# A change to a kernel

A Trainium2 kernel in Tile. Each change is traced through the code before it is run; then its result is given, and at the end why.

## The inputs

From the reference program:

~~~python
kernel_name = 'mk_cond_resid_d1_seqx_r2_c37050'
_drawn_inputs = setup_inputs
def setup_inputs(seed: int=0):
    np.random.seed(seed)
    _w = jnp.asarray
    def _rec_inputs():
        import jax
        import jax.numpy as jnp
        _rk = jax.random.key(seed)
        x = 7.22e-05 + 1 * jax.random.normal(jax.random.fold_in(_rk, 1), (8, 512, 1024), jnp.float32)
        _lenS = 512 - jax.random.randint(jax.random.fold_in(_rk, 7), (8,), 0, max(1, 512 // 4) + 1, jnp.int32)
        _lenS2 = 512 - jax.random.randint(jax.random.fold_in(_rk, 8), (8,), 0, max(1, 512 // 4) + 1, jnp.int32)
        cond_2048 = jax.random.bernoulli(jax.random.fold_in(_rk, 11), 0.5063, (8, 1024)).astype(jnp.float32)
        return (x, cond_2048)
    x, cond_2048 = _rec_inputs()
    def _L0_cond_setup():
        import jax, jax.numpy as jnp
        import numpy as np
        NH = 8
        NEG = -1e+30
        key = jax.random.key(seed)
        k1, k2, k3, k4 = jax.random.split(key, 4)
        B, D, T = (4, 512, 1024)
        x = jax.random.normal(k1, (B, D, T), dtype=jnp.float32)
        mask = jax.random.randint(k2, (B, T), 0, 2).astype(jnp.float32)
        lim = float(np.sqrt(6.0 / (D + D)))
        Wq = jax.random.uniform(k3, (D, D), dtype=jnp.float32, minval=-lim, maxval=lim)
        Wo = jax.random.uniform(k4, (D, D), dtype=jnp.float32, minval=-lim, maxval=lim)
        return {'x': x, 'mask': mask, 'Wq': Wq, 'Wo': Wo}
    _L0_cond_all = _L0_cond_setup()
    _L0_cond_in = {k: v for k, v in _L0_cond_all.items() if k in ('Wq', 'Wo')}
    del _L0_cond_all
    return {'x': x, 'cond_2048': cond_2048, 'L0_cond_Wq': _L0_cond_in['Wq'], 'L0_cond_Wo': _L0_cond_in['Wo']}
def setup_inputs(seed=0):
    import zlib
    import numpy as np
    out = dict(_drawn_inputs(seed))
    spreads = {}
    factors = {}
    for name, (base, spread) in spreads.items():
        noise = np.random.default_rng([zlib.crc32(name.encode()), seed]).standard_normal(out[name].shape)
        drawn = base * np.exp(spread * noise) if base else spread * noise
        out[name] = jnp.asarray(drawn.astype(out[name].dtype))
    for name, factor in factors.items():
        out[name] = (out[name] * factor).astype(out[name].dtype)
    return out
~~~

## The kernel

This version passes the check below. Parts that the changes do not touch are left out, as marked.

~~~python
import math
from collections import deque
from contextlib import ExitStack
import concourse.bass as bass
import concourse.tile as tile
from concourse import mybir
from concourse.masks import make_identity
from concourse._compat import with_exitstack
F32 = mybir.dt.float32
I32 = mybir.dt.int32
AF = mybir.ActivationFunctionType
ALU = mybir.AluOpType
AX = mybir.AxisListType
PSUM = bass.MemoryType.PSUM
DRAM = bass.MemoryType.DRAM
NH = 8
NEG = -1e30
BIG = 3.0e38
Q = 32
NK = 576
TINY = 1e-26
@with_exitstack
def attention_of_all_tokens(ctx, tc, x, mask, out, ident, wqT, woT):
    nc = tc.nc
    B, D, T = x.shape
    P = 128
    DK = D // NH
    SCALE = 1.0 / math.sqrt(DK)
    ND = D // P
    NT = T // P
    NB = 512
    NN = T // NB
    G = NB // P
    A = P // Q
    sb = ctx.enter_context(tc.tile_pool(name="gsb", bufs=2))
    ps = ctx.enter_context(tc.tile_pool(name="gps", bufs=2, space=PSUM))
    dr = ctx.enter_context(tc.tile_pool(name="gdr", bufs=2, space=DRAM))
    def bank(name):
        return ps.tile([P, NB], F32, tag="t", name=name, bufs=4)
    xs, cqs, ncs, npens = {}, {}, {}, {}
    def load_batch(b):
        xs[b] = []
        for c in range(ND):
            xt = sb.tile([P, T], F32, tag="x", name=f"x_{b}_{c}", bufs=ND)
            nc.sync.dma_start(xt, x[b, c * P : (c + 1) * P, :])
            xs[b].append(xt)
    def load_mask(b):
        cq = sb.tile([P, NT], F32, tag="cq", name=f"cq_{b}")
        with nc.allow_non_contiguous_dma(reason="a column of the mask"):
            nc.sync.dma_start(cq, mask[b].rearrange("(t p) -> p t", p=P))
        n = sb.tile([P, NB], F32, tag="nc", name=f"nc_{b}")
# ... lines 52 to 57 left out
        npen = sb.tile([P, T], F32, tag="npen", name=f"npen_{b}")
# ... lines 59 to 62 left out
    def prep_tasks(b, pr):
        nm = f"{b}_{pr}"
        qT = sb.tile([P, T], F32, tag="qT", name=f"qT_{nm}", bufs=1)
        def project(n):
# ... lines 67 to 79 left out
            for h in range(2):
                rows = slice(h * DK, (h + 1) * DK)
                q2 = sb.tile([P, T], F32, tag="q2", name=f"q2_{nm}_{h}", bufs=3)
# ... lines 83 to 85 left out
                k2 = sb.tile([P, NB], F32, tag="k2", name=f"k2_{nm}_{h}", bufs=3)
                nc.gpsimd.tensor_tensor(k2, q2[:, 0:NB], ncs[b], ALU.mult)
                q2s[b, pr, h], k2s[b, pr, h] = q2, k2
        def values():
            v = sb.tile([P, T], F32, tag="v", name=f"v_{nm}", bufs=1)
            nc.vector.transpose(
                v.rearrange("p (j b) -> p b j", j=Q), qT.rearrange("p (b j) -> p b j", j=Q)
            )
            vds[b, pr] = dr.tile([P, T], F32, tag="vd", name=f"vd_{nm}", bufs=3)
            nc.sync.dma_start(vds[b, pr], v)
        return [lambda n=n: project(n) for n in range(NN)] + [values]
    vds = {}
    def spread(b, pr, h):
        if (b, pr) not in vds:
            return
        v4 = sb.tile([P, DK, T // Q], F32, tag="v4", name=f"v4_{b}_{pr}_{h}", bufs=2)
        for a in range(A):
            nc.sync.dma_start(
                v4[a * Q : (a + 1) * Q, :, :].rearrange("i (d j) b -> i d (j b)", d=2),
                vds[b, pr][h * DK : (h + 1) * DK, :].rearrange("(d i) n -> i d n", i=Q),
            )
        v4s[b, pr, h] = v4
    es, rs, sums, ris, tes, rbs, cTs, avs = {}, {}, {}, {}, {}, {}, {}, {}
    def scores(u):
        b, pr, h, c = u
        nm = "%d_%d_%d_%d" % u
        q2, k2 = q2s[b, pr, h], k2s[b, pr, h]
        s = ps.tile([P, T], F32, tag="s", name=f"s_{nm}")
        for r in range(2):
            at = (c * P + r * NB) % T
            nc.tensor.matmul(
                s[:, r * NB : (r + 1) * NB],
                q2[r * DK : (r + 1) * DK, at : at + P],
                k2[r * DK : (r + 1) * DK, :],
                start=True,
                stop=True,
            )
        if c == 0:
            sums[b, pr, h] = sb.tile([P, NT], F32, tag="sum", name=f"sum_{nm}")
            rs[b, pr, h] = sb.tile([P, T // Q, NT, Q], F32, tag="r", name=f"r_{nm}")
        e = sb.tile([P, T], F32, tag="e", name=f"e_{nm}", bufs=3)
        least = sb.tile([P, 1], F32, tag="least", name=f"least_{nm}", bufs=4)
        nc.vector.tensor_tensor_reduce(
            e, s, npens[b], cqs[b][:, c : c + 1], BIG, ALU.add, ALU.min, least
        )
        nc.scalar.activation(
            e, e, AF.Exp, bias=least, scale=-1.0, accum_out=sums[b, pr, h][:, c : c + 1]
        )
        es[u] = e
    def turn(u):
        b, pr, h, c = u
        nc.vector.transpose(
            rs[b, pr, h][:, :, c, :], es.pop(u).rearrange("p (b j) -> p b j", j=Q)
        )
    def invert(head):
        ris[head] = sb.tile([P, NT], F32, tag="ri", name="ri_%d_%d_%d" % head)
        nc.vector.reciprocal(ris[head], sums.pop(head))
    def shares(head):
# ... lines 144 to 148 left out
        rt = sb.tile([NT, P], F32, tag="rt", name=f"rt_{nm}")
        nc.scalar.copy(rt, pt[:NT, :P])
        row = dr.tile([NT, P], F32, tag="row", name=f"row_{nm}")
        nc.sync.dma_start(row, rt)
        if h == 0:
            rbs[b, pr] = sb.tile([P, T], F32, tag="rb", name=f"rb_{nm}", bufs=1)
# ... lines 155 to 158 left out
    def attend(head, part):
# ... lines 160 to 178 left out
        rows = slice(h * DK, (h + 1) * DK)
        if h == 0:
            tes[b, pr] = [
                sb.tile([P, NT, A, Q], F32, tag=f"te{m}", name=f"te{m}_{nm}", bufs=1)
                for m in range(2)
            ]
            cTs[b, pr] = [
                sb.tile([P, NB], F32, tag="cT", name=f"cT_{nm}_{n}", bufs=10) for n in range(NN)
# ... lines 187 to 206 left out
    def output(b, ec, n):
        nm = f"{b}_{ec}_{n}"
        cols = slice(n * NB, (n + 1) * NB)
        xr = sb.tile([P, NB], F32, tag="xr", name=f"xr_{nm}")
        nc.sync.dma_start(xr, x[b, ec * P : (ec + 1) * P, cols])
        po = bank(f"po_{nm}")
        for dc in range(ND):
            nc.tensor.matmul(
                po,
                woT[:, dc, ec * P : (ec + 1) * P],
                cTs[b, dc][n],
                start=(dc == 0),
                stop=(dc == ND - 1),
            )
        o = sb.tile([P, NB], F32, tag="o", name=f"o_{nm}")
        nc.scalar.copy(o, po)
        nc.gpsimd.tensor_tensor(o, o, xr, ALU.add)
        nc.scalar.dma_start(out[b, ec * P : (ec + 1) * P, cols], o)
# ... lines 225 to 227 left out
    with tc.manual_schedule():
# ... lines 229 to 235 left out
        for i in range(len(heads) + 1):
# ... lines 237 to 247 left out
            for s in range(NT // 2):
                for c in (2 * s, 2 * s + 1):
                    if head:
                        scores((*head, c))
                    if last:
                        turn(last)
                        if last[3] == NT - 1:
                            invert(last[:3])
                    last = (*head, c) if head else None
                if s in (1, 2) and before:
                    attend(before, s - 1)
                    if s == 2 and order.index(before[:2]) + 1 < len(order):
                        spread(*order[order.index(before[:2]) + 1], before[2])
                if s in (0, 3):
                    if preps:
                        preps.popleft()()
                    if outs and not (head and head[2] == 0):
                        outs.popleft()()
                if s == 0 and before:
                    shares(before)
        while outs:
            outs.popleft()()
def attention_of_kept_tokens(ctx, tc, x, mask, wq, wo, out, ident, wqT, woT, verdict, flag):
    nc = tc.nc
    B, D, T = x.shape
    P = 128
    DK = D // NH
    SCALE = 1.0 / math.sqrt(DK)
    ND = D // P
    NT = T // P
    NB = 512
    NN = T // NB
    G = NB // P
    A = P // Q
    NQ = 4
    KH = NK // 2
    sizes = [min(P, NK - c * P) for c in range(-(-NK // P))]
    NC = len(sizes)
    LAST = NC - 1
    assert sizes[LAST] == DK == P // 2
    W = NC * P
    sb = ctx.enter_context(tc.tile_pool(name="fsb", bufs=2))
    ps = ctx.enter_context(tc.tile_pool(name="fps", bufs=2, space=PSUM))
    dr = ctx.enter_context(tc.tile_pool(name="fdr", bufs=2, space=DRAM))
    keep = ctx.enter_context(tc.tile_pool(name="keep", bufs=1))
    count = keep.tile([P, NK], F32, name="count")
    quadrant = keep.tile([P, A], F32, name="quadrant")
    within = keep.tile([P, Q], F32, name="within")
    key = keep.tile([P, NC], F32, name="key")
    kept = keep.tile([P, B], F32, name="kept")
    origin = keep.tile([P, B, NT], I32, name="origin")
    placed = keep.tile([P, B, NT], F32, name="placed")
    block_origin = keep.tile([P, B, NT], I32, name="block_origin")
    pads = keep.tile([P, B, NC], F32, name="pads")
    pens = keep.tile([P, B, NC], F32, name="pens")
    low = keep.tile([P, 2, LAST], F32, name="low")
    lowest = keep.tile([P, DK], F32, name="lowest")
    sums = [keep.tile([P, 2, NC], F32, name=f"sums_{i}") for i in range(2)]
    ris = [keep.tile([P, Q], F32, name=f"ris_{i}") for i in range(2)]
    ranks = dr.tile([B * NT, P], F32, name="ranks", bufs=1)
    def bank(name):
        return ps.tile([P, NB], F32, tag="t", name=name, bufs=4)
    weights = {}
    xs, xbars, xmeans, xds, xins, xcs, valids, searches = {}, {}, {}, {}, {}, {}, {}, {}
    stores = [[], []]
    def load_batch(b, queue=None):
        features = x[b].rearrange("(p d) t -> d p t", d=ND)
        xs[b] = []
        for r in range(NN):
            xs[b].append(sb.tile([P, ND, NB], F32, tag="x", name=f"x_{b}_{r}", bufs=NN))
            for d in range(ND):
                (queue or nc.sync).dma_start(
                    xs[b][r][:, d, :], features[d][..., r * NB : (r + 1) * NB]
                )
    def queries_of(b):
        valid = sb.tile([P, NK], F32, tag="valid", name=f"valid_{b}")
        nc.gpsimd.tensor_scalar(valid, count, kept[:, b : b + 1], None, ALU.is_lt)
        part = sb.tile([P, KH], F32, tag="part", name=f"part_{b}")
        for r in range(2):
            rows = slice(r * DK, (r + 1) * DK)
            nc.gpsimd.tensor_copy(part[rows, :], valid[rows, r * KH : (r + 1) * KH])
        valids[b] = valid, part
    def turn_first(i):
        r, at = divmod(i * P, NB)
        pt = bank(f"xt_0_{i}")
        for d in range(ND):
            nc.tensor.transpose(pt[:, d * P : (d + 1) * P], xs[0][r][:, d, at : at + P], ident)
        if i == 0:
            xds[0] = dr.tile([T, D], F32, tag="xd", name="xd_0")
        tag = "oc" if i < NC else "xin"
        xt = sb.tile([P, D], F32, tag=tag, name=f"xt_0_{i}", bufs=NC)
        nc.scalar.copy(
            xt.rearrange("p (a d f) -> p a d f", a=A, d=ND),
            pt.rearrange("p (d a f) -> p a d f", d=ND, a=A),
        )
        nc.gpsimd.dma_start(xds[0][i * P : (i + 1) * P, :], xt)
    def mean_first():
        xbars[0] = sb.tile([P, ND, NN], F32, tag="xbar", name="xbar_0")
        for r in range(NN):
            nc.vector.tensor_reduce(xbars[0][:, :, r], xs[0][r], axis=AX.X, op=ALU.add)
    def turn(b, i):
        n = T // NQ
        r, at = divmod(i * n, NB)
        if i == 0:
            xds[b] = dr.tile([T, D], F32, tag="xd", name=f"xd_{b}")
        xt = sb.tile([P, n // Q, P], F32, tag="xt", name=f"xt_{b}_{i}", bufs=2)
        nc.vector.transpose(
            xt.rearrange("p k (d f) -> p k d f", d=ND),
            xs[b][r][:, :, at : at + n].rearrange("p d (k t) -> p k d t", t=Q),
        )
        def store():
            for a in range(A):
                to = xds[b][i * n : (i + 1) * n, a * P : (a + 1) * P]
                nc.sync.dma_start(
                    to.rearrange("(k t) c -> t k c", t=Q), xt[a * Q : (a + 1) * Q, :, :]
                )
        stores[1].append(store)
    def add_features(b, i):
        r, d = divmod(i, ND)
        if i == 0:
            xbars[b] = sb.tile([P, ND, NN], F32, tag="xbar", name=f"xbar_{b}")
        junk = sb.tile([P, NB], F32, tag="junka", name=f"junka_{b}_{i}", bufs=1)
        nc.scalar.activation(junk, xs[b][r][:, d, :], AF.Copy, accum_out=xbars[b][:, d, r : r + 1])
    def mean_of(b):
        total = sb.tile([P, ND], F32, tag="total", name=f"total_{b}")
        nc.vector.tensor_tensor(total, xbars[b][:, :, 0], xbars[b][:, :, 1], ALU.add)
        xmeans[b] = sb.tile([P, ND, A], F32, tag="mean", name=f"mean_{b}")
        nc.vector.tensor_tensor(
            xmeans[b],
            total.unsqueeze(2).to_broadcast([P, ND, A]),
            quadrant.unsqueeze(1).to_broadcast([P, ND, A]),
            ALU.mult,
        )
    def place_ranks(b):
        rank = sb.tile([P, T], F32, tag="rank", name=f"rank_{b}", bufs=1)
        found = sb.tile([P, NC], F32, tag="found", name=f"found_{b}")
        source = sb.tile([P, NC], I32, tag="source", name=f"source_{b}")
        searches[b] = rank, found, source
    def load_ranks(b, queue=None):
        place_ranks(b)
        (queue or nc.sync).dma_start(
            searches[b][0],
            ranks[b * NT : (b + 1) * NT, :].rearrange("c p -> (c p)").partition_broadcast(P),
        )
    def search(b, i):
        rank, found, source = searches[b]
        junk = sb.tile([P, T], F32, tag="junk", name=f"junk_{b}_{i}", bufs=1)
        col = slice(i, i + 1)
        n = T - i * P
        nc.vector.tensor_scalar(
            junk[:, :n], rank[:, i * P :], key[:, col], 0.0, ALU.is_le, ALU.add, accum_out=found[:, col]
        )
        nc.vector.tensor_scalar(
            source[:, col], found[:, col], float(i * P), float(T - 1), ALU.add, ALU.min
        )
    def gather(b, i):
        n = sizes[i]
        if i == 0:
            xins[b] = []
        xin = sb.tile([P, D], F32, tag="xin", name=f"xin_{b}_{i}", bufs=NC)
        nc.gpsimd.indirect_dma_start(
            out=xin[:n, :],
            out_offset=None,
            in_=xds[b],
            in_offset=bass.IndirectOffsetOnAxis(ap=searches[b][2][:n, i : i + 1], axis=0),
        )
        xins[b].append(xin)
# ... lines 415 to 427 left out
    def put_mean(b):
        xcs[b] = sb.tile([P, ND, NK], F32, tag="xc", name=f"xc_{b}", bufs=1)
        pm = bank(f"mean_{b}")
        for d in range(ND):
            nc.tensor.matmul(
                pm[d * Q : (d + 1) * Q, :A], within, xmeans[b][:, d, :], start=True, stop=True
            )
        nc.vector.tensor_scalar(xcs[b][:, :, NK - 1], pm[:, :A], 1.0 / T, None, ALU.mult)
    qTs, vs, tops, biases = {}, {}, {}, {}
    def project(pair, hf):
        b, pr = pair
        nm = f"{b}_{pr}"
        if hf == 0:
            qTs[pair] = sb.tile([P, W], F32, tag="qT", name=f"qT_{nm}", bufs=4)
        qT = qTs[pair]
        cols = slice(hf * KH, (hf + 1) * KH)
        pq = bank(f"pq_{nm}_{hf}")
        for d in range(ND):
            nc.tensor.matmul(
                pq[:, :KH],
                wqT[:, d, pr * P : (pr + 1) * P],
                xcs[b][:, d, cols],
                start=(d == 0),
                stop=(d == ND - 1),
            )
        nc.scalar.copy(qT[:, cols], pq[:, :KH])
        if hf == 1:
            nc.scalar.copy(qT[:, NK:W], pq[:, KH - DK : KH])
    def values(pair):
        nm = "%d_%d" % pair
        qT = qTs[pair]
        v = sb.tile([P, NC, P], F32, tag="v", name=f"v_{nm}", bufs=4)
        for at, n in ((0, LAST), (LAST, 1)):
            pt = bank(f"v_{nm}_{at}")
            for i in range(n):
                c = at + i
                nc.tensor.transpose(
                    pt[:, i * P : (i + 1) * P], qT[:, c * P : (c + 1) * P], ident
                )
            nc.scalar.copy(
                v[:, at : at + n, :], pt[:, : n * P].rearrange("p (c d) -> p c d", d=P)
            )
        vs[pair] = v
        sq = sb.tile([P, NC, P], F32, tag="sq", name=f"sq_{nm}", bufs=1)
        nc.scalar.activation(sq, v, AF.Square)
        lengths = sb.tile([P, 2 * NC], F32, tag="len", name=f"len_{nm}")
        nc.vector.tensor_reduce(
            lengths,
            sq.rearrange("p c (h d) -> p (c h) d", h=2),
            axis=AX.X,
            op=ALU.add,
        )
        tops[pair] = sb.tile([P, 1], F32, tag="top", name=f"top_{nm}")
        nc.vector.tensor_reduce(tops[pair], lengths, axis=AX.X, op=ALU.max)
    def bias_of(pair):
        b, pr = pair
        pt = bank(f"top_{b}_{pr}")
        nc.tensor.transpose(pt[:, :P], tops.pop(pair).to_broadcast([P, P]), ident)
        m = sb.tile([P, 1], F32, tag="m", name=f"m_{b}_{pr}")
        nc.vector.tensor_reduce(m, pt[:, :P], axis=AX.X, op=ALU.max)
        nc.vector.tensor_scalar(m, m, -SCALE, None, ALU.mult)
        biases[pair] = sb.tile([P, NC], F32, tag="bias", name=f"bias_{b}_{pr}")
        nc.vector.tensor_scalar(biases[pair], pens[:, b, :], m, None, ALU.add)
    es, rbs, cTs = {}, {}, {}
    def scores(pair, c):
        qT, nm = qTs[pair], "%d_%d_%d" % (*pair, c)
        heads = [slice(h * DK, (h + 1) * DK) for h in range(2)]
        keys = slice(c * P, c * P + sizes[c])
        if c < LAST:
            e = sb.tile([P, 2, 2, KH], F32, tag="e", name=f"e_{nm}", bufs=6)
        else:
            e = sb.tile([P, 1, 2, KH], F32, tag="el", name=f"el_{nm}")
            s = ps.tile([P, 2, NB], F32, tag="s", name=f"s_{nm}")
        for hf in range(2):
            queries = slice(hf * KH, (hf + 1) * KH)
            to = slice(0, P)
            if c < LAST:
                s = ps.tile([P, 2, NB], F32, tag="s", name=f"s_{nm}_{hf}")
            else:
                to = slice(hf * DK, (hf + 1) * DK)
            for h in range(2):
                nc.tensor.matmul(
                    s[to, h, :KH], qT[heads[h], keys], qT[heads[h], queries], start=True, stop=True
                )
            if c < LAST or hf == 1:
                nc.scalar.activation(
                    e[:, hf if c < LAST else 0, :, :],
                    s[:, :, :KH],
                    AF.Exp,
                    bias=biases[pair][:, c : c + 1],
                    scale=SCALE,
                )
        es[pair, c] = e
    def add_up(pair, c):
        b, pr = pair
        valid, part = valids[b]
        e = es[pair, c]
        for h in range(2):
            junk = sb.tile([P, T], F32, tag="junk", name=f"junk_{b}_{pr}_{c}_{h}", bufs=1)
# ... lines 527 to 537 left out
    def weigh(pair, av, c, hf):
        v, e = vs[pair], es[pair, c]
        for h in range(2):
            head = slice(h * DK, (h + 1) * DK)
            keys = slice(0, P) if c < LAST else slice(hf * DK, (hf + 1) * DK)
            nc.tensor.matmul(
                av[head, :KH],
                v[keys, c, head],
                e[keys, hf if c < LAST else 0, h, :],
                start=(c == 0),
                stop=(c == LAST),
            )
    def attend(pair):
        nm = "%d_%d" % pair
        av = [bank(f"av_{nm}_{hf}") for hf in range(2)]
        for c in range(NC):
            for hf in range(2):
                weigh(pair, av[hf], c, hf)
        cT = sb.tile([P, NK], F32, tag="cT", name=f"cT_{nm}", bufs=ND + 3)
        for hf in range(2):
            nc.scalar.copy(cT[:, hf * KH : (hf + 1) * KH], av[hf][:, :KH])
        cTs[pair] = cT
    def attend_last(pair):
        nm = "%d_%d" % pair
        inv = inverses(pair)
        cTs[pair] = sb.tile([P, NK], F32, tag="cT", name=f"cT_{nm}", bufs=ND + 3)
# ... lines 564 to 573 left out
    def spread(pair, inv):
        rb = rbs[pair] = sb.tile([P, W], F32, tag="rb", name="rb_%d_%d" % pair)
# ... lines 576 to 587 left out
    def inverses(pair):
        b, pr = pair
        acc, ri = sums[pr % 2], ris[pr % 2]
        for h in range(2):
            nc.vector.tensor_tensor(acc[:, h, :], acc[:, h, :], pads[:, b, :], ALU.add)
        nc.vector.tensor_tensor(low, low, acc[:, :, :LAST], ALU.min)
        nc.vector.tensor_scalar(acc[:, :, :LAST], acc[:, :, :LAST], TINY, None, ALU.max)
        inv = ri[:, : 2 * NC].rearrange("p (h c) -> p h c", h=2)
        nc.vector.reciprocal(inv[:, :, :LAST], acc[:, :, :LAST])
        nc.vector.tensor_copy(inv[:, :, LAST], acc[:, :, LAST])
        return inv
    def invert(pair):
# ... lines 600 to 602 left out
        rt = sb.tile([P, Q], F32, tag="rt", name=f"rt_{b}_{pr}")
        nc.vector.transpose(rt, ri)
        row = dr.tile([2, NC, A, Q], F32, tag="row", name=f"row_{b}_{pr}")
# ... lines 606 to 609 left out
        rb = sb.tile([P, W], F32, tag="rb", name=f"rb_{b}_{pr}")
        for h in range(2):
            nc.sync.dma_start(
                rb[h * DK : (h + 1) * DK, :],
                row[h].rearrange("c a j -> (c a j)").partition_broadcast(DK),
            )
        rbs[pair] = rb
    def sum_last(pair):
        rb = rbs[pair]
        end = rb[:, NK - DK : NK]
        nc.vector.tensor_tensor(end, end, rb[:, NK:W], ALU.add)
        nc.vector.tensor_tensor(lowest, lowest, end, ALU.min)
        nc.vector.tensor_scalar(end, end, TINY, None, ALU.max)
        nc.vector.reciprocal(end, end)
    def contexts(pair):
        sum_last(pair)
        cT, rb = cTs[pair], rbs.pop(pair)
        nc.vector.tensor_tensor(cT, cT, rb[:, :NK], ALU.mult)
        nc.vector.tensor_copy(cT[:, NK - 1 : NK], qTs.pop(pair)[:, NK - 1 : NK])
    ods, gs, xrs = {}, {}, {}
    places = [slice(DK + c * P, DK + (c + 1) * P) for c in range(LAST)] + [slice(0, DK)]
    def output(b, i):
        n = sizes[i]
        if i == 0:
            ods[b] = dr.tile([NK, D], F32, tag="od", name=f"od_{b}")
        po = bank(f"po_{b}_{i}")
        oc = sb.tile([P, D], F32, tag="oc", name=f"oc_{b}_{i}", bufs=NC)
        parts = 2 if i == LAST else 1
        w = D // parts
        for pr in range(ND):
            for k in range(parts):
                nc.tensor.matmul(
                    po[k * n : (k + 1) * n, :w],
                    cTs[b, pr][:, i * P : i * P + n],
                    woT[:, pr, k * w : (k + 1) * w],
                    start=(pr == 0),
                    stop=(pr == ND - 1),
                )
        nc.scalar.copy(oc[:, :w], po[:, :w])
        for k in range(parts):
            nc.gpsimd.dma_start(
                ods[b][places[i], k * w : (k + 1) * w], oc[k * n : (k + 1) * n, :w]
            )
    partials = {}
    def begin_output(b, i):
        n = sizes[i]
        po = bank(f"pa_{b}_{i}")
        for pr in range(ND - 1):
# ... lines 658 to 664 left out
        pa = sb.tile([P, D], F32, tag="xin", name=f"pa_{b}_{i}", bufs=NC)
        nc.scalar.copy(pa[:n, :], po[:n, :])
        partials[i] = pa
    def end_output(b, i):
        n = sizes[i]
        if i == 0:
            ods[b] = dr.tile([NK, D], F32, tag="od", name=f"od_{b}")
# ... lines 672 to 679 left out
        oc = sb.tile([P, D], F32, tag="oc", name=f"oc_{b}_{i}", bufs=NC)
        nc.vector.tensor_tensor(oc[:n, :], po[:n, :], partials[i][:n, :], ALU.add)
        nc.sync.dma_start(ods[b][places[i], :], oc[:n, :])
    BLOCKS = range(B - 1)
    def place_blocks():
        for a in range(A):
            for j in range(A):
                nc.vector.tensor_copy(
                    block_origin[a * Q : (a + 1) * Q, :, j::A],
                    placed[j * Q : (j + 1) * Q, :, a * (NT // A) : (a + 1) * (NT // A)],
                )
    def in_blocks(t):
        return t.rearrange("(k f) (a n) -> a f k n", f=Q, a=A)
    def load_rest(b):
        xr = sb.tile([P, D // Q, T // A], F32, tag="xr", name=f"xr_{b}", bufs=1)
        for a in range(A):
            nc.sync.dma_start(xr[a * Q : (a + 1) * Q, :, :], in_blocks(x[b])[a])
        xrs[b] = xr
    def finish_blocks(b, i):
        o = sb.tile([P, D // Q, Q], F32, tag="o", name=f"o_{b}_{i}", bufs=2)
        nc.vector.transpose(o.rearrange("p k t -> p (k t)"), gs[b, i])
        xr = xrs[b]
        to = xr[:, :, i * Q : (i + 1) * Q]
        nc.vector.tensor_tensor(to, o, to, ALU.add)
        n = NT if b + 2 < B else G
        if (i + 1) % n == 0:
            cols = slice((i + 1 - n) * Q, (i + 1) * Q)
            def store():
                for a in range(A):
                    nc.sync.dma_start(
                        in_blocks(out[b])[a][:, :, cols], xr[a * Q : (a + 1) * Q, :, cols]
                    )
            stores[0].append(store)
    def fetch_last(b):
        for i in range(NT):
            tag, bufs = ("xin", NC) if i < NC else ("g", NT)
            g = sb.tile([P, D], F32, tag=tag, name=f"g_{b}_{i}", bufs=bufs)
            rows = min(NK, DK + (i + 1) * P)
            nc.gpsimd.indirect_dma_start(
                out=g,
                out_offset=None,
                in_=ods[b][0:rows, :],
                in_offset=bass.IndirectOffsetOnAxis(ap=origin[:, b, i : i + 1], axis=0),
            )
            gs[b, i] = g
    def fetch(b):
        for i in range(NT):
            g = sb.tile([P, D], F32, tag="g", name=f"g_{b}_{i}", bufs=NT)
            nc.gpsimd.indirect_dma_start(
                out=g,
                out_offset=None,
                in_=ods[b],
                in_offset=bass.IndirectOffsetOnAxis(
                    ap=block_origin[:, b, i : i + 1], axis=0
                ),
            )
            gs[b, i] = g
    def finish_tokens(b, i):
        r, at = divmod(i * P, NB)
        xr = xs[b][r][:, :, at : at + P]
        pt = bank(f"o_{b}_{i}")
        for d in range(ND):
            nc.tensor.transpose(pt[:, d * P : (d + 1) * P], gs[b, i][:, d::ND], ident)
        nc.vector.tensor_tensor(xr, pt.rearrange("p (d t) -> p d t", d=ND), xr, ALU.add)
        nc.scalar.dma_start(
            out[b, :, i * P : (i + 1) * P].rearrange("(p d) t -> p d t", d=ND), xr
        )
    def issue_stores():
        for store in stores[1]:
            store()
        stores[1] = stores[0]
        stores[0] = []
# ... lines 752 to 782 left out
    def load_weights(w, nm, queue=None):
        ws = []
        for e in range(ND):
            t = sb.tile([P, D], F32, tag="g", name=f"{nm}_{e}", bufs=NT)
            (queue or nc.sync).dma_start(t, w[e * P : (e + 1) * P, :])
            ws.append(t)
        return ws
    def order_columns(w, nm):
        ws = []
        for e in range(ND):
            t = sb.tile([P, D], F32, tag="g", name=f"{nm}_in_order_{e}", bufs=NT)
            nc.scalar.copy(
                t.rearrange("p (a d f) -> p a d f", a=A, d=ND),
                w[e].rearrange("p (a f d) -> p a d f", a=A, d=ND),
            )
            ws.append(t)
        return ws
    def turn_weights(wT, nm, d):
        pt = bank(f"{nm}_t{d}")
        for e in range(ND):
            nc.tensor.transpose(
                pt[:, e * P : (e + 1) * P], weights[nm][e][:, d * P : (d + 1) * P], ident
            )
        nc.scalar.copy(wT[:, d, :], pt)
    def early():
        BC = B * NT
        mrow = keep.tile([BC, P], F32, name="mrow")
        nc.sync.dma_start(mrow, mask.rearrange("b (c p) -> (b c) p", p=P))
        load_batch(0)
        make_identity(nc, ident)
        ones = keep.tile([P, P], F32, name="ones")
        nc.gpsimd.memset(ones, 1.0)
        upto = keep.tile([P, P], F32, name="upto")
        before = keep.tile([BC, B, NT], F32, name="before")
        same = keep.tile([BC, B], F32, name="same")
        def where(t, src, pattern, op, base, mult):
            nc.gpsimd.affine_select(
                t, src, pattern=pattern, compare_op=op, fill=0.0, base=base, channel_multiplier=mult
            )
        where(upto, ones, [[1, P]], ALU.is_ge, 0, -1)
        where(same, ones[:BC, :B], [[-NT, B]], ALU.is_ge, 0, 1)
        where(same, same, [[NT, B]], ALU.is_ge, NT - 1, -1)
        nc.gpsimd.tensor_copy(before, same.unsqueeze(2).to_broadcast([BC, B, NT]))
        where(before, before, [[NT, B], [1, NT]], ALU.is_gt, 0, -1)
        nc.gpsimd.iota(
            key, pattern=[[P, NC]], base=0, channel_multiplier=1, allow_small_or_imprecise_dtypes=True
        )
        nc.gpsimd.iota(
            count,
            pattern=[[1, NK]],
            base=0,
            channel_multiplier=0,
            allow_small_or_imprecise_dtypes=True,
        )
        for ri in ris:
            nc.gpsimd.memset(ri, 1.0)
        nc.vector.tensor_reduce(
            quadrant, ident.rearrange("p (a f) -> p a f", a=A), axis=AX.X, op=ALU.add
        )
        nc.vector.tensor_reduce(
            within, ident.rearrange("p (a f) -> p f a", a=A), axis=AX.X, op=ALU.add
        )
        totals = keep.tile([BC, 2], F32, name="totals")
        spread = keep.tile([BC, 2, P], F32, name="spread")
        odd = keep.tile([BC, P], F32, name="odd")
        nc.vector.tensor_reduce(totals[:, 0:1], mrow, axis=AX.X, op=ALU.add)
        nc.vector.tensor_tensor(odd, mrow, mrow, ALU.mult)
        nc.vector.tensor_tensor(odd, odd, mrow, ALU.not_equal)
        nc.vector.tensor_reduce(totals[:, 1:2], odd, axis=AX.X, op=ALU.add)
        nc.vector.tensor_copy(spread, totals.unsqueeze(2).to_broadcast([BC, 2, P]))
        pt = bank("mcol_t")
        nc.tensor.transpose(pt[:, :BC], mrow, ident[:BC, :BC])
        mcol = keep.tile([P, BC], F32, name="mcol")
        nc.scalar.copy(mcol, pt[:, :BC])
        pr = bank("rank_t")
        nc.tensor.matmul(pr[:BC, :P], mcol, upto, start=True, stop=False)
        nc.tensor.matmul(
            pr[:BC, :P], before.rearrange("p b c -> p (b c)"), spread[:, 0, :], start=False, stop=True
        )
        pk = bank("kept_t")
        nc.tensor.matmul(pk[:, 0:B], spread[:, 0, :], same, start=True, stop=True)
        nc.tensor.matmul(pk[:, B : B + 1], spread[:, 1, :], ones[:BC, 0:1], start=True, stop=True)
        rank = keep.tile([BC, P], F32, name="rank_row")
        nc.scalar.copy(rank, pr[:BC, :P])
        nc.gpsimd.dma_start(ranks, rank)
        place_ranks(0)
        for r in range(NN):
            pt = bank(f"rank_{r}")
            for i in range(G):
                chunk = r * G + i
                nc.tensor.matmul(
                    pt[:, i * P : (i + 1) * P],
                    ident[:BC, chunk : chunk + 1].to_broadcast([BC, P]),
                    rank,
                    start=True,
                    stop=True,
                )
            nc.scalar.copy(searches[0][0][:, r * NB : (r + 1) * NB], pt)
            if r == 0:
                for i in range(NT):
                    turn_first(i)
        nc.vector.tensor_scalar(key[DK:P, LAST:NC], key[DK:P, LAST:NC], float(-DK), None, ALU.add)
        nc.vector.tensor_copy(kept, pk[:, 0:B])
        most = keep.tile([P, 2], F32, name="most")
        nc.vector.tensor_scalar(most[:, 1:2], pk[:, B : B + 1], float(T), None, ALU.mult)
        nc.vector.tensor_reduce(most[:, 0:1], kept, axis=AX.X, op=ALU.max)
        nc.vector.tensor_tensor(most[:, 0:1], most[:, 0:1], most[:, 1:2], ALU.add)
        nc.vector.tensor_scalar(verdict, most[:, 0:1], float(2 * T), None, ALU.min)
        home = keep.tile([BC, P], F32, name="home")
        nc.vector.tensor_scalar(home, rank, float(-NK), None, ALU.add)
        nc.vector.tensor_tensor(home, home, mrow, ALU.mult)
        nc.vector.tensor_scalar(home, home, float(NK - 1 + DK), None, ALU.add)
        wrap = keep.tile([BC, P], F32, name="wrap")
        nc.vector.tensor_scalar(wrap, home, float(NK), float(-NK), ALU.is_ge, ALU.mult)
        nc.vector.tensor_tensor(home, home, wrap, ALU.add)
        nc.vector.memset(low, 1.0)
        nc.vector.memset(lowest, 1.0)
        nc.vector.memset(flag, 1)
        for b in range(B):
            nc.vector.tensor_scalar(pads[:, b, :], key, kept[:, b : b + 1], None, ALU.is_ge)
        nc.vector.tensor_scalar(pens, pads, NEG, None, ALU.mult)
        mean_first()
        for i in range(NC):
            search(0, i)
        pt = bank("home_t")
        nc.tensor.transpose(pt[:, :BC], home, ident[:BC, :BC])
        nc.vector.tensor_copy(placed, pt[:, :BC].rearrange("p (b c) -> p b c", c=NT))
        nc.vector.tensor_copy(origin, placed)
    def late():
        weights["wq"] = order_columns(load_weights(wq, "wq"), "wq")
        mean_of(0)
        for i in range(NC):
            gather(0, i)
        queries_of(0)
        load_batch(1, nc.gpsimd)
        load_ranks(1, nc.gpsimd)
        put_mean(0)
        for i in range(NC):
            collect(0, i)
            if i < ND:
                turn_weights(wqT, "wq", i)
        weights["wo"] = load_weights(wo, "wo", nc.gpsimd)
        for hf in range(2):
            project(pairs[0], hf)
# ... lines 927 to 929 left out
        TURN = [(0, 2), (0, 4), (1, 0), (1, 1)]
        SEARCH = {(1, 0): (0, 1), (1, 1): (2,), (1, 2): (3,), (1, 3): (4,)}
        LATER = {(1, 1): (0,), (1, 2): (1,), (1, 3): (2, 3), (1, 4): (4,)}
        FINISH = {
# ... lines 934 to 941 left out
        FINISH_LAST = {(3, 1): (0, 1), (3, 2): (2, 3), (3, 3): (4,)}
        for p, pair in enumerate(pairs):
# ... lines 944 to 946 left out
            for c in range(NC):
# ... lines 948 to 956 left out
                if p + 1 == len(pairs):
                    if c == 1:
                        spread(before, inv)
                        contexts(before)
                elif c == (4, 2, 3, 4)[pr] and before:
                    contexts(before)
                if (p, c) in ((2, 3), (len(pairs) - 2, 1)):
                    bias_of(pairs[p + 1])
                if b + 1 < B:
                    if (pr, c) in TURN:
                        turn(b + 1, TURN.index((pr, c)))
                    if pr < 2 and pr * NC + c < NN * ND:
                        add_features(b + 1, pr * NC + c)
                    if pr == 1 and c == 3:
                        mean_of(b + 1)
                    for i in (SEARCH if b else LATER).get((pr, c), ()):
                        search(b + 1, i)
                    if pr == 0 and c == 1:
                        queries_of(b + 1)
                    if pr == 1 and c == (3 if b else LAST):
                        for i in range(NC):
                            gather(b + 1, i)
                if pr == 3 and c == 0 and b + 2 < B:
                    load_batch(b + 2)
                    load_ranks(b + 2)
                if pr == 1 and c == 2 and b > 0:
                    load_rest(b - 1)
                if pr == 2 and c == 0 and b > 0:
                    fetch(b - 1)
                if p == 2 and c == 2:
                    place_blocks()
                for i in (FINISH if b + 1 < B or pr == 0 else FINISH_LAST).get((pr, c), ()):
                    of = b - 2 if pr == 0 else b - 1
                    if of in BLOCKS:
                        finish_blocks(of, i)
                for task in todo[c]:
                    task()
                issue_stores()
            if p + 1 < len(pairs):
                attend(pair)
        last = pairs[-1]
        add_up(last, LAST)
        attend_last(last)
        for i in (0, LAST, *range(1, LAST)):
            end_output(B - 1, i)
        for i in range(5, NT):
            finish_blocks(B - 2, i)
        issue_stores()
        worst = sb.tile([P, 2], F32, tag="worst", name="worst")
        nc.vector.tensor_reduce(
            worst[:, 0:1], low.rearrange("p h c -> p (h c)"), axis=AX.X, op=ALU.min
        )
        nc.vector.tensor_reduce(worst[:, 1:2], lowest, axis=AX.X, op=ALU.min)
        nc.vector.tensor_tensor(worst[:, 0:1], worst[:, 0:1], worst[:, 1:2], ALU.min)
        pt = bank("worst_t")
        nc.tensor.transpose(pt[:1, :P], worst[:, 0:1], ident)
        one = sb.tile([1, 1], F32, tag="one", name="one")
# ... lines 1014 to 1022 left out
def turn_all_weights(ctx, tc, weights, ident):
    nc = tc.nc
    P, ND, D = weights[0][1].shape
    sb = ctx.enter_context(tc.tile_pool(name="wsb", bufs=2 * ND))
    ps = ctx.enter_context(tc.tile_pool(name="wps", bufs=2, space=PSUM))
    for k, (w, wT) in enumerate(weights):
        rows = []
        for e in range(ND):
            t = sb.tile([P, D], F32, tag="w", name=f"w_{k}_{e}")
            nc.sync.dma_start(t, w[e * P : (e + 1) * P, :])
            rows.append(t)
        for d in range(ND):
            pt = ps.tile([P, D], F32, tag="wt", name=f"wt_{k}_{d}")
            for e in range(ND):
                nc.tensor.transpose(
                    pt[:, e * P : (e + 1) * P], rows[e][:, d * P : (d + 1) * P], ident
                )
            nc.scalar.copy(wT[:, d, :], pt)
# ... lines 1041 to 1049 left out
):
    nc = tc.nc
    B, D, T = x.shape
    P = 128
    ND = D // P
    const = ctx.enter_context(tc.tile_pool(name="const", bufs=1))
    ident = const.tile([P, P], F32, name="ident")
    wqT = const.tile([P, ND, D], F32, name="wqT")
    woT = const.tile([P, ND, D], F32, name="woT")
    verdict = const.tile([P, 1], I32, name="verdict")
    flag = const.tile([1, 1], I32, name="flag")
    with ExitStack() as pools:
        early, late = attention_of_kept_tokens(
            pools, tc, x, mask, wq, wo, out, ident, wqT, woT, verdict, flag
        )
        with tc.manual_schedule():
            early()
        fit = nc.values_load(verdict[0:1, 0:1], min_val=0, max_val=2 * T)
        with tc.If(fit < NK):
            with tc.manual_schedule():
                late()
    again = nc.values_load(flag[0:1, 0:1], min_val=0, max_val=1)
    with tc.If(again > 0):
        turn_all_weights(tc, [(wq, wqT), (wo, woT)], ident)
        attention_of_all_tokens(tc, x, mask, out, ident, wqT, woT)
_INS = ['x', 'cond_2048', 'L0_cond_Wq', 'L0_cond_Wo']
_OUTS = [((8, 512, 1024), 'float32')]
def kernel(**inputs):
    import numpy as _np
    import concourse.bacc as _bacc
    import concourse.tile as _tile
    from concourse import mybir as _mybir
    from concourse.bass_utils import run_bass_kernel_spmd as _run
    nc = _bacc.Bacc("TRN2", target_bir_lowering=False, num_devices=1)
    arrays, args = {}, []
    for name in _INS:
        a = _np.ascontiguousarray(inputs[name])
        arrays[f"in_{name}_dram"] = a
        args.append(nc.dram_tensor(f"in_{name}_dram", a.shape, _mybir.dt.from_np(a.dtype), kind="ExternalInput").ap())
    for i, (shape, dtype) in enumerate(_OUTS):
        dt = _mybir.dt.from_np(_np.dtype(dtype))
        args.append(nc.dram_tensor(f"out_{i}_dram", shape, dt, kind="ExternalOutput").ap())
    with _tile.TileContext(nc) as tc:
        kernel_body(tc, *args)
    r = _run(nc, [arrays], core_ids=[0])
    got = tuple(r.results[0][f"out_{i}_dram"] for i in range(len(_OUTS)))
    return got[0]
~~~

## The check

Each version is built for the chip and then run in the instruction-level simulator with its race detector on. The run must end, and the outputs must be finite and agree with the reference within bounds. A version can fail by a data race, a semaphore race, a deadlock, NaN or inf, wrong values, a read of memory that it has not written, or a refusal by the build. The simulator fills memory that was never written with NaN and refuses most reads of bytes that still belong to an earlier tile. Tile gives a tile its slot at its first write; tiles of one tag take their slots in the order in which the code first writes them, while other ready work may be reordered; a deadlock over slots is found when the kernel is built.

## Change 1, to the kernel above

~~~diff
--- before.py
+++ after.py
@@ -17,7 +17,8 @@
 NEG = -1e30
 BIG = 3.0e38
 Q = 32
-NK = 576
+SHORT = 544
+LONG = 576
 TINY = 1e-26
 @with_exitstack
 def attention_of_all_tokens(ctx, tc, x, mask, out, ident, wqT, woT):
@@ -280,17 +281,24 @@
     G = NB // P
     A = P // Q
     NQ = 4
-    KH = NK // 2
-    sizes = [min(P, NK - c * P) for c in range(-(-NK // P))]
-    NC = len(sizes)
+    NC = -(-LONG // P)
     LAST = NC - 1
-    assert sizes[LAST] == DK == P // 2
+    LP = LAST * P
     W = NC * P
+    assert LP < SHORT < LONG == LP + DK and DK == P // 2
+    NK = KH = END = 0
+    sizes, places = [], []
+    def fit_to(n):
+        nonlocal NK, KH, END
+        NK, KH, END = n, n // 2, n - LP
+        assert DK % END == 0
+        sizes[:] = [P] * LAST + [END]
+        places[:] = [slice(END + c * P, END + (c + 1) * P) for c in range(LAST)] + [slice(0, END)]
     sb = ctx.enter_context(tc.tile_pool(name="fsb", bufs=2))
     ps = ctx.enter_context(tc.tile_pool(name="fps", bufs=2, space=PSUM))
     dr = ctx.enter_context(tc.tile_pool(name="fdr", bufs=2, space=DRAM))
     keep = ctx.enter_context(tc.tile_pool(name="keep", bufs=1))
-    count = keep.tile([P, NK], F32, name="count")
+    count = keep.tile([P, LONG], F32, name="count")
     quadrant = keep.tile([P, A], F32, name="quadrant")
     within = keep.tile([P, Q], F32, name="within")
     key = keep.tile([P, NC], F32, name="key")
@@ -304,6 +312,8 @@
     lowest = keep.tile([P, DK], F32, name="lowest")
     sums = [keep.tile([P, 2, NC], F32, name=f"sums_{i}") for i in range(2)]
     ris = [keep.tile([P, Q], F32, name=f"ris_{i}") for i in range(2)]
+    homes = [keep.tile([B * NT, P], F32, name=f"home_{i}") for i in range(2)]
+    seen = {}
     ranks = dr.tile([B * NT, P], F32, name="ranks", bufs=1)
     def bank(name):
         return ps.tile([P, NB], F32, tag="t", name=name, bufs=4)
@@ -321,7 +331,7 @@
                 )
     def queries_of(b):
         valid = sb.tile([P, NK], F32, tag="valid", name=f"valid_{b}")
-        nc.gpsimd.tensor_scalar(valid, count, kept[:, b : b + 1], None, ALU.is_lt)
+        nc.gpsimd.tensor_scalar(valid, count[:, :NK], kept[:, b : b + 1], None, ALU.is_lt)
         part = sb.tile([P, KH], F32, tag="part", name=f"part_{b}")
         for r in range(2):
             rows = slice(r * DK, (r + 1) * DK)
@@ -333,7 +343,7 @@
         for d in range(ND):
             nc.tensor.transpose(pt[:, d * P : (d + 1) * P], xs[0][r][:, d, at : at + P], ident)
         if i == 0:
-            xds[0] = dr.tile([T, D], F32, tag="xd", name="xd_0")
+            xds[0] = dr.tile([T, D], F32, tag="xd_0", name="xd_0", bufs=1)
         tag = "oc" if i < NC else "xin"
         xt = sb.tile([P, D], F32, tag=tag, name=f"xt_0_{i}", bufs=NC)
         nc.scalar.copy(
@@ -342,7 +352,7 @@
         )
         nc.gpsimd.dma_start(xds[0][i * P : (i + 1) * P, :], xt)
     def mean_first():
-        xbars[0] = sb.tile([P, ND, NN], F32, tag="xbar", name="xbar_0")
+        xbars[0] = keep.tile([P, ND, NN], F32, name="xbar_0")
         for r in range(NN):
             nc.vector.tensor_reduce(xbars[0][:, :, r], xs[0][r], axis=AX.X, op=ALU.add)
     def turn(b, i):
@@ -381,7 +391,10 @@
     def place_ranks(b):
         rank = sb.tile([P, T], F32, tag="rank", name=f"rank_{b}", bufs=1)
         found = sb.tile([P, NC], F32, tag="found", name=f"found_{b}")
-        source = sb.tile([P, NC], I32, tag="source", name=f"source_{b}")
+        if b:
+            source = sb.tile([P, NC], I32, tag="source", name=f"source_{b}")
+        else:
+            source = keep.tile([P, NC], I32, name="source_0")
         searches[b] = rank, found, source
     def load_ranks(b, queue=None):
         place_ranks(b)
@@ -452,7 +465,10 @@
             )
         nc.scalar.copy(qT[:, cols], pq[:, :KH])
         if hf == 1:
-            nc.scalar.copy(qT[:, NK:W], pq[:, KH - DK : KH])
+            nc.scalar.copy(
+                qT[:, NK:W].rearrange("p (r k) -> p r k", k=END),
+                pq[:, KH - END : KH].unsqueeze(1).to_broadcast([P, (W - NK) // END, END]),
+            )
     def values(pair):
         nm = "%d_%d" % pair
         qT = qTs[pair]
@@ -492,7 +508,7 @@
     def scores(pair, c):
         qT, nm = qTs[pair], "%d_%d_%d" % (*pair, c)
         heads = [slice(h * DK, (h + 1) * DK) for h in range(2)]
-        keys = slice(c * P, c * P + sizes[c])
+        keys = slice(c * P, c * P + (P if c < LAST else DK))
         if c < LAST:
             e = sb.tile([P, 2, 2, KH], F32, tag="e", name=f"e_{nm}", bufs=6)
         else:
@@ -616,8 +632,8 @@
         rbs[pair] = rb
     def sum_last(pair):
         rb = rbs[pair]
-        end = rb[:, NK - DK : NK]
-        nc.vector.tensor_tensor(end, end, rb[:, NK:W], ALU.add)
+        end = rb[:, LP : LP + DK]
+        nc.vector.tensor_tensor(end, end, rb[:, LP + DK : W], ALU.add)
         nc.vector.tensor_tensor(lowest, lowest, end, ALU.min)
         nc.vector.tensor_scalar(end, end, TINY, None, ALU.max)
         nc.vector.reciprocal(end, end)
@@ -627,7 +643,6 @@
         nc.vector.tensor_tensor(cT, cT, rb[:, :NK], ALU.mult)
         nc.vector.tensor_copy(cT[:, NK - 1 : NK], qTs.pop(pair)[:, NK - 1 : NK])
     ods, gs, xrs = {}, {}, {}
-    places = [slice(DK + c * P, DK + (c + 1) * P) for c in range(LAST)] + [slice(0, DK)]
     def output(b, i):
         n = sizes[i]
         if i == 0:
@@ -714,7 +729,7 @@
         for i in range(NT):
             tag, bufs = ("xin", NC) if i < NC else ("g", NT)
             g = sb.tile([P, D], F32, tag=tag, name=f"g_{b}_{i}", bufs=bufs)
-            rows = min(NK, DK + (i + 1) * P)
+            rows = min(NK, END + (i + 1) * P)
             nc.gpsimd.indirect_dma_start(
                 out=g,
                 out_offset=None,
@@ -829,7 +844,7 @@
         )
         nc.gpsimd.iota(
             count,
-            pattern=[[1, NK]],
+            pattern=[[1, LONG]],
             base=0,
             channel_multiplier=0,
             allow_small_or_imprecise_dtypes=True,
@@ -865,6 +880,7 @@
         rank = keep.tile([BC, P], F32, name="rank_row")
         nc.scalar.copy(rank, pr[:BC, :P])
         nc.gpsimd.dma_start(ranks, rank)
+        seen["mrow"], seen["rank"] = mrow, rank
         place_ranks(0)
         for r in range(NN):
             pt = bank(f"rank_{r}")
@@ -888,13 +904,6 @@
         nc.vector.tensor_reduce(most[:, 0:1], kept, axis=AX.X, op=ALU.max)
         nc.vector.tensor_tensor(most[:, 0:1], most[:, 0:1], most[:, 1:2], ALU.add)
         nc.vector.tensor_scalar(verdict, most[:, 0:1], float(2 * T), None, ALU.min)
-        home = keep.tile([BC, P], F32, name="home")
-        nc.vector.tensor_scalar(home, rank, float(-NK), None, ALU.add)
-        nc.vector.tensor_tensor(home, home, mrow, ALU.mult)
-        nc.vector.tensor_scalar(home, home, float(NK - 1 + DK), None, ALU.add)
-        wrap = keep.tile([BC, P], F32, name="wrap")
-        nc.vector.tensor_scalar(wrap, home, float(NK), float(-NK), ALU.is_ge, ALU.mult)
-        nc.vector.tensor_tensor(home, home, wrap, ALU.add)
         nc.vector.memset(low, 1.0)
         nc.vector.memset(lowest, 1.0)
         nc.vector.memset(flag, 1)
@@ -904,11 +913,21 @@
         mean_first()
         for i in range(NC):
             search(0, i)
+    def place_all():
+        BC = B * NT
+        mrow, rank = seen["mrow"], seen["rank"]
+        home, wrap = homes
+        nc.vector.tensor_scalar(home, rank, float(-NK), None, ALU.add)
+        nc.vector.tensor_tensor(home, home, mrow, ALU.mult)
+        nc.vector.tensor_scalar(home, home, float(NK - 1 + END), None, ALU.add)
+        nc.vector.tensor_scalar(wrap, home, float(NK), float(-NK), ALU.is_ge, ALU.mult)
+        nc.vector.tensor_tensor(home, home, wrap, ALU.add)
         pt = bank("home_t")
         nc.tensor.transpose(pt[:, :BC], home, ident[:BC, :BC])
         nc.vector.tensor_copy(placed, pt[:, :BC].rearrange("p (b c) -> p b c", c=NT))
         nc.vector.tensor_copy(origin, placed)
-    def late():
+    def late(n):
+        fit_to(n)
         weights["wq"] = order_columns(load_weights(wq, "wq"), "wq")
         mean_of(0)
         for i in range(NC):
@@ -983,6 +1002,8 @@
                     load_rest(b - 1)
                 if pr == 2 and c == 0 and b > 0:
                     fetch(b - 1)
+                if p == 1 and c == 4:
+                    place_all()
                 if p == 2 and c == 2:
                     place_blocks()
                 for i in (FINISH if b + 1 < B or pr == 0 else FINISH_LAST).get((pr, c), ()):
@@ -1065,9 +1086,13 @@
         with tc.manual_schedule():
             early()
         fit = nc.values_load(verdict[0:1, 0:1], min_val=0, max_val=2 * T)
-        with tc.If(fit < NK):
+        with tc.If(fit < SHORT) as short:
             with tc.manual_schedule():
-                late()
+                late(SHORT)
+        with short.Else():
+            with tc.If(fit < LONG):
+                with tc.manual_schedule():
+                    late(LONG)
     again = nc.values_load(flag[0:1, 0:1], min_val=0, max_val=1)
     with tc.If(again > 0):
         turn_all_weights(tc, [(wq, wqT), (wo, woT)], ident)
~~~

### Trace

1. The diff, hunk by hunk.
 - Constants: `NK` becomes `SHORT` = 544 and `LONG` = 576.
 - `fit_to(n)` sets NK, KH, END and refills `sizes` and `places`. NC = 5, LAST = 4, LP = 512, W = 640.
 - `count` has LONG columns, and `queries_of` slices it.
 - `homes` and `seen` are added to hold rank data for later.
 - `xds[0]` gets its own DRAM tag. `xbars[0]` and `source_0` move to `keep`.
 - `project` fills `qT[:, NK:W]` with repeats of the last END columns.
 - `scores` uses DK keys in the last chunk.
 - `sum_last` uses LP and DK. `places` moves out of its old spot, and `fetch_last` uses END.
 - The home computation moves from `early` to `place_all`, called at p == 1, c == 4.
 - `late(n)` is traced twice, under an If and its Else.

2. State shared by the two traces of `late`. What does `late(LONG)` read that `late(SHORT)` has let go at trace time? `mean_of(0)` reads `xbars[0]`, now in `keep` (bufs=1, own name). `gather(0, i)` reads `xds[0]`, tag `xd_0`, and `searches[0][2]`, now `source_0` in `keep`. `xs[0]` loses its two slots to `load_batch(1)`, but its printed readers, `turn_first` and `mean_first`, run in `early`. `kept`, `pads`, `pens`, `low`, `lowest` and `ris` are all in `keep`. The dictionaries for later batches are refilled by each trace. Closed for the printed lines.

3. Padding of `qT`. With SHORT, NK = 544, W - NK = 96, END = 32: three repeats of 32. The source is `pq[:, 240:272]` of the second half, that is tokens 512..543. Columns 512..639 therefore hold four copies. With LONG there is one repeat of 64, as before. The source is a ScalarE PSUM read with a broadcast step and the destination is SBUF in fp32. Closed.

4. Are duplicated keys counted twice? In the last chunk `keys` = 512..575, so each half writes 64 rows of `s`: two copies of 32 tokens. `key` in column LAST is 512..575 on partitions 0..63, and again on 64..127 after the `-DK`. Rows 32..63 and 96..127 carry keys 544..575. In the short branch kept < 544, so `ALU.is_ge` puts 1 in `pads` and `pens` is -1e30 there, making e exactly 0. In `weigh`, `keys` is 64 rows of `v` and `e`, all of them written. Closed by the mask.

5. Sums. `end = rb[:, 512:576]` plus `rb[:, 576:640]`, each 64 wide in both variants. Rows that are only padding give 1 + 1 = 2, so the minimum and reciprocal stay healthy. `contexts` then reads only `rb[:, :544]`, and column 543 is replaced by the mean's own projection. Closed.

6. Homes. For a kept token of rank r (from 1), home = r - 1 + END, less NK once it reaches NK. For r = 513 and END = 32 that is 544, which wraps to 0. `places[4]` is slice(0, 32) and chunk 0 goes to 32..159, which agrees. A dropped token gets 543 + 32 - 544 = 31, the row of index 543, the mean. `fetch_last` bounds: END + (i + 1) * 128, capped at NK. The token with the largest rank up to block i has home at most END - 1 + (i + 1) * 128. Closed.

7. Is `placed` written before its first reader? `place_all` comes at p = 1, c = 4. The printed readers are `place_blocks` at p = 2, c = 2 and `fetch_last` through `origin`, whose call is not printed. `place_all` takes one "t" bank, a PE transpose of [64, 128] and a VectorE read that ends it. `homes`, `seen["mrow"]` and `seen["rank"]` are in `keep`. Closed for the printed reader.

8. Users of `sizes[LAST]`, now 32 in the short trace. `gather` writes `xin[:32, :]`; `collect` is partly left out. `end_output` reads `po[:n, :]` and `partials[i][:n, :]`, limited to n rows.
 `output` has `parts = 2 if i == LAST else 1` and w = 256. Its matmuls write `po[k * n : (k + 1) * n, :w]`. For LONG, n = 64: partitions 0..63 and 64..127, a full cover. For SHORT, n = 32: partitions 0..31 and 32..63 only. The start partitions 0 and 32 are legal column tiles.

9. What then reads `po`? `nc.scalar.copy(oc[:, :w], po[:, :w])` reads all 128 partitions by 256 columns. Does anything write `po[64:128, :256]` in this tile? `po = bank(f"po_{b}_{i}")` takes a slot of tag "t" with bufs=4, and the matmuls in the loop are its only writers. Could the matmul cover the rest? The Trainium skill's PSUM page says a matmul touches the bits of the 32-partition quadrants it writes and leaves data elsewhere untouched; quadrants 2 and 3 are not among them. So those 64 partitions still hold whatever tile had the bank before (a projection, a transpose or an `av`).
 The DMAs send only `oc[0:32]` and `oc[32:64]`, so values would not reach `out`, but the read itself is one the simulator refuses: bytes of an earlier tile in a reused bank. This suspicion does not close.

10. Is the line reached? The task list that calls `output` is left out. `output` is the printed writer of `ods[b]`, which `fetch(b)` reads for batches up to B - 2, while `end_output` is called for B - 1. It therefore has to run for the earlier batches. At run time the short branch needs the largest kept count below 544. The mask has 1024 draws at 0.5063: mean about 518, deviation 16. Each row is below 544 with probability near 0.945, all eight near 0.63. The constant 544 suggests a branch meant to be taken. In the long branch n = 64 and the fault is absent.

11. Other short-branch sizes. `scores` in the last chunk writes 64 + 64 rows of `s`, a full cover, so its full-height activation is sound. `valid` is [128, 544] and `part` [128, 272], filled by both halves. Tags shared by the two traces take the larger size, so no space worry arises; `homes` replaces two earlier `keep` tiles of the same size. Closed.

12. Weighing. The algebra of both widths agrees, and the carried state was moved to lasting buffers. The one open finding is in `output`: with END = 32 the two parts cover 64 partitions while the ScalarE copy reads 128. It is met at the first last-chunk `output` whenever the short branch runs. The forecast is a refused read of another tile's data; the remaining doubt is whether this mask enters that branch.

Verdict before the run: it reads memory that it has not written, or goes out of bounds (chance of passing: 22 in 100).

### Result

The version read memory that it had not written, or went out of bounds.

~~~text
RuntimeError: Attempt to read data for psum tensor po_0_4_1552 (id: 137) accessed memory that's potentially conflicting with
  - po_0_2_1489 (line 319, id: 131)
~~~

## Trying a fix

Step 9 found this fault: `po_0_4_1552` (id 137) is the last chunk of batch 0, and `po_0_2_1489` (line 319, id 131) is the earlier tile in its bank. The copy needs exactly `parts * n` rows: 64 for `SHORT`, 128 otherwise.

~~~diff
--- before.py
+++ after.py
@@ -661,5 +661,6 @@
                     stop=(pr == ND - 1),
                 )
-        nc.scalar.copy(oc[:, :w], po[:, :w])
+        rows = parts * n
+        nc.scalar.copy(oc[:rows, :w], po[:rows, :w])
         for k in range(parts):
             nc.gpsimd.dma_start(
~~~

The copy now reads only what the matmuls wrote, and the two DMAs send rows 0..31 and 32..63, all filled. Full chunks and the long branch keep 128 rows. No tile, bank or instruction is added. The risk is a second fault behind the first: the left-out lines of `collect`, `spread`, `begin_output` and `end_output`, or the later batches' fetches, were not all reached. `collect` and `place_all` for batch 0 had likely run already, which favours a pass. Chance of passing: 77 in 100.

The patched version passed the check.

The run confirms that this copy was the one refused read; the patched version was not run on a chip. The patch cures the fault: the copy reads just what the matmuls wrote, and it gives up no overlap and no part of the change. The cause's "64 for `SHORT`" holds for the last chunk alone, since the full chunks of the short branch copy 128 rows. The forecast's "had likely run already" rests on left-out lines. No other printed place needs the mend.

## Why change 1 failed

The deciding rule, that most reads of bytes which still belong to an earlier tile are refused, a ScalarE copy's among them, comes from the stated check and the message. Before the change n was 64 = DK in the last chunk, so 2 × 64 filled the 128 partitions.

On a chip the stale rows would land in `oc[64:128]`, which the two DMAs, `oc[k * n : (k + 1) * n, :w]` for k = 0 and 1, never send. By the code only the checker objects; not run.

The trace in hindsight. The forecast was right, and step 9 decided it. Step 9's guess at the earlier owner, "(a projection, a transpose or an `av`)", is false: the message names an earlier output chunk. Step 8's "`collect` is partly left out" is also false: no line of `collect` is printed.

Step 10 left open whether the short branch runs. With n = 64 the two parts cover all of `po[:, :w]` that the copy reads, so the refusal shows that it did run. Step 10 also inferred the call of `output` from `fetch(b)`, as the task list is left out; the message confirms the call. Steps 2 and 7 close only for printed lines, and step 8 closes nothing; the pass of the patched version showed no fault behind them.

To carry over. When a change makes a chunk size variable, look for constants that were fitted to the old size, such as a part count of 2, and check that the parts times the new size still fill every partition that a later full-height copy reads, or narrow the copy to the rows that are written.
